# A change to a kernel

A Trainium2 kernel in raw Bass. Each change is traced through the code before it is run; then its result is given, and at the end why.

## The inputs

From the reference program:

~~~python
kernel_name = 'mk_xattn_ffn_d1_seqx_r4_4b1ec3'
~~~

The reference program's inputs, by name, type and shape:

~~~text
x: float32 [4, 512, 512]
ctx_512: float32 [4, 512, 128]
L0_xattn_Wq: float32 [128, 128]
L0_xattn_Wk: float32 [128, 128]
L0_xattn_gamma_raw: float32 []
L0_ffn_gate_w: float32 [8, 512]
L0_ffn_w1: float32 [8, 512, 352]
L0_ffn_w3: float32 [8, 512, 352]
L0_ffn_w2: float32 [8, 352, 512]
L0_ffn_sw1: float32 [512, 704]
L0_ffn_sw3: float32 [512, 704]
L0_ffn_sw2: float32 [704, 512]
~~~

## The kernel

This version passes the check below.

~~~python
from contextlib import ExitStack
import concourse.bass as bass
from concourse import mybir
ALU = mybir.AluOpType
ACT = mybir.ActivationFunctionType
F32 = mybir.dt.float32
BF16 = mybir.dt.bfloat16
I32 = mybir.dt.int32
AX = mybir.AxisListType
P = 128
B, N, DM = 4, 512, 512
DC = 128
HEADS, DH = 4, 32
TOPK_KEEP = int(N * 0.3)
NT = N // P
KC = DM // P
TT = B * NT
E, FI = 8, 352
FS = 2 * FI
SC = -(-FS // P)
FC = -(-FI // P)
SLOTS = 2
PAIRS = TT * P * SLOTS
ET = (PAIRS + E * (P - 1)) // P
HALVINGS = 24
LN_EPS = 1e-5
SIM_SCALE = 1.0 / (float(DH) ** 0.5 * HEADS)
def landed(j, par):
    return 8 * (j + 2 - par)
def chunk_rows(width, c):
    return min(P, width - c * P)
def build(nc, x, ctxt, wq, wk, gamma, gate_w, w1, w3, w2, sw1, sw3, sw2, out, z_dram, res_dram, y_dram):
    with ExitStack() as stack:
        def sb(name, shape, dt=F32):
            return stack.enter_context(nc.sbuf_tensor(name, shape, dt))
        def sem(name):
            return stack.enter_context(nc.semaphore(name))
        w1_sb = sb("w1_sb", [P, E * KC * FI])
        w3_sb = sb("w3_sb", [P, E * KC * FI])
        w2_sb = sb("w2_sb", [P, E * FC * DM])
        sw1_sb = sb("sw1_sb", [P, KC, FS])
        sw3_sb = sb("sw3_sb", [P, KC, FS])
        sw2_sb = sb("sw2_sb", [P, SC, DM])
        w1_v = w1_sb[:].rearrange("p (e k i) -> p e k i", e=E, k=KC)
        w3_v = w3_sb[:].rearrange("p (e k i) -> p e k i", e=E, k=KC)
        w2_v = w2_sb[:].rearrange("p (e c n) -> p e c n", e=E, c=FC)
        def over_w2(at, width):
            return w2_sb[:, at:at + width]
        x1 = [over_w2(i * NT * DM, NT * DM).rearrange("p (t n) -> p t n", t=NT) for i in range(2)]
        hgs = over_w2(2 * NT * DM, SC * N).rearrange("p (c n) -> p c n", c=SC)
        z = over_w2(2 * NT * DM + SC * N, NT * DM).rearrange("p (t n) -> p t n", t=NT)
        zT1 = over_w2(3 * NT * DM + SC * N, KC * N).rearrange("p (k n) -> p k n", k=KC)
        room = sb("room", [P, 8 * 1024])
        def in_room(at, width):
            return room[:, at:at + width]
        S = in_room(0, NT * N).rearrange("p (t n) -> p t n", t=NT)
        A = in_room(NT * N, NT * N).rearrange("p (t n) -> p t n", t=NT)
        zT0 = in_room(2 * NT * N, KC * N).rearrange("p (k n) -> p k n", k=KC)
        c_in = in_room(3 * NT * N, NT * DC).rearrange("p (t d) -> p t d", t=NT)
        cT = in_room(3 * NT * N + N, N)
        qT = in_room(3 * NT * N + 2 * N, N)
        kT = in_room(3 * NT * N + 3 * N, N)
        zT = [zT0, zT1]
        zg = [in_room(i * DM, DM) for i in range(2)]
        zgT = [in_room((2 + i) * DM, DM).rearrange("p (k n) -> p k n", k=KC) for i in range(2)]
        ysb = [in_room((4 + i) * DM, DM) for i in range(2)]
        esil = [in_room(6 * DM + i * FI, FI) for i in range(2)]
        ehg = [in_room(6 * DM + (2 + i) * FI, FI) for i in range(2)]
        hgT = [in_room(6 * DM + 4 * FI + i * FC * P, FC * P).rearrange("p (c n) -> p c n", c=FC) for i in range(2)]
        row0 = w1_sb[:, 0:TT * DM].rearrange("p (t n) -> p t n", t=TT)
        row1 = w3_sb[:, 0:TT * DM].rearrange("p (t n) -> p t n", t=TT)
        res = w2_sb[:, 0:TT * DM].rearrange("p (t n) -> p t n", t=TT)
        ident = sb("ident", [P, P])
        wqk = sw2_sb[:, 0, 0:2 * DC].rearrange("p (a d) -> p a d", a=2)
        wT = sb("wT", [P, 2, DC])
        gw_in = sw2_sb[0:E, 1, :]
        gwT = sb("gwT", [P, KC, E])
        ssil = over_w2(4 * NT * DM + SC * N, N)
        junk = sb("junk", [P, 2, N], mybir.dt.uint8)
        gam = sb("gam", [P, 4])
        pows = sb("pows", [P, HALVINGS + 1])
        wtab = sb("wtab", [P, HALVINGS + 1])
        big = sb("big", [P, 1])
        tD = sb("tD", [P, NT])
        cnt = sb("cnt", [P, NT])
        okc = sb("okc", [P, NT])
        thr = sb("thr", [P, NT])
        st1 = sb("st1", [P, NT, 6])
        mv1 = sb("mv1", [P, NT, 2])
        mv2 = sb("mv2", [P, NT, 2])
        sc1 = sb("sc1", [P, 3, NT])
        sc2 = sb("sc2", [P, 3, NT])
        mhalf = sb("mhalf", [P, NT])
        lg = sb("lg", [P, TT, E])
        ps = stack.enter_context(nc.psum_tensor("ps", [P, 8, 512], F32))
        def bank(i):
            return ps[:, i, :]
        sems = {}
        def sm(name):
            if name not in sems:
                sems[name] = sem(name)
            return sems[name]
        tables = 6 * DM + 4 * FI + 2 * FC * P
        rt = in_room(tables, 6 * TT * E).rearrange("p (a n) -> p a n", a=6)
        iota_e = sb("iota_e", [P, E])
        spare = 4 * NT * DM + SC * N + N
        iota_q = over_w2(spare, P)
        tri = over_w2(spare + P, P)
        ones = over_w2(spare + 2 * P, P)
        iota_j = over_w2(spare + 3 * P, ET)
        tok = sb("tok", [P, TT])
        r16 = sb("r16", [P, 12, TT])
        etab = sb("etab", [P, ET], I32)
        posi = sb("posi", [P, SLOTS, TT], I32)
        tables += 6 * TT * E
        qoh = [in_room(tables + i * P, P) for i in range(2)]
        joh = [in_room(tables + 2 * P + i * ET, ET) for i in range(2)]
        tables += 2 * P + 2 * ET
        e8 = in_room(tables, 6 * E).rearrange("p (a e) -> p a e", a=6)
        tables += 6 * E
        qi, ji = [in_room(tables + i * SLOTS * TT, SLOTS * TT).bitcast(I32).rearrange("p (s t) -> p s t", s=SLOTS) for i in range(2)]
        tokid = sb("tokid", [P, ET], I32)
        gidx = [sb(f"gidx{i}", [P, 1], I32) for i in range(2)]
        consts = sm("consts")
        wload = sm("wload")
        block = stack.enter_context(nc.Block())
        INV_T = 2
        HG0 = 4
        EZ, EH, EHT, EY = 0, 1, 5, 6
        def store_res(sp, b):
            sp.wait_ge(sm("y_added"), NT * (b + 1))
            sp.dma_start(res_dram[b * N:(b + 1) * N].rearrange("(t p) n -> p t n", p=P), x1[b % 2]).then_inc(sm("res_out"), 16)
        @block.sync
        def _(sp):
            sp.dma_start(wqk[:, 0, :], wq[:]).then_inc(sm("wq_in"), 16)
            sp.dma_start(wqk[:, 1, :], wk[:]).then_inc(sm("wq_in"), 16)
            sp.dma_start(gw_in, gate_w[:]).then_inc(sm("wq_in"), 16)
            sp.dma_start(gam[:, 0:1], gamma[:].broadcast_to([P, 1])).then_inc(sm("gamma_in"), 16)
            def load_batch(b):
                if b >= 1:
                    sp.wait_ge(sm("ctx_turned"), b)
                sp.dma_start(c_in, ctxt[b].rearrange("(t p) d -> p t d", p=P)).then_inc(sm(f"ctx_in{b % 2}"), 16)
                if b >= 2:
                    sp.wait_ge(sm("res_out"), 16 * (b - 1))
                sp.dma_start(x1[b % 2], x[b].rearrange("(t p) n -> p t n", p=P)).then_inc(sm(f"x_in{b % 2}"), 16)
            load_batch(0)
            sp.dma_start(sw1_sb[:], sw1.rearrange("(k p) i -> p k i", p=P)).then_inc(sm("sw1_in"), 16)
            sp.dma_start(sw3_sb[:], sw3.rearrange("(k p) i -> p k i", p=P)).then_inc(sm("sw1_in"), 16)
            load_batch(1)
            sp.wait_ge(sm("w_turned"), 1)
            full = FS // P
            sp.dma_start(sw2_sb[:, 0:full, :], sw2[0:full * P].rearrange("(c p) n -> p c n", p=P)).then_inc(sm("sw2_in"), 16)
            sp.dma_start(sw2_sb[0:FS - full * P, full, :], sw2[full * P:FS]).then_inc(sm("sw2_in"), 16)
            for e in range(E):
                sp.dma_start(w1_v[:, e], w1[e].rearrange("(k p) i -> p k i", p=P)).then_inc(wload, 16)
                sp.dma_start(w3_v[:, e], w3[e].rearrange("(k p) i -> p k i", p=P)).then_inc(wload, 16)
            for b in range(B):
                sp.wait_ge(sm("z_done"), NT * (b + 1))
                sp.dma_start(z_dram[b * N:(b + 1) * N].rearrange("(t p) n -> p t n", p=P), z).then_inc(sm("z_out"), 16)
                if b >= 1:
                    store_res(sp, b - 1)
                    if b + 1 < B:
                        load_batch(b + 1)
            store_res(sp, B - 1)
            sp.wait_ge(sm("res_out"), 16 * B)
            sp.wait_ge(sm("z_out"), 16 * B)
            sp.wait_ge(sm("tokid_made"), 1)
            fullf = FI // P
            for e in range(E):
                sp.dma_start(w2_v[:, e, 0:fullf, :], w2[e, 0:fullf * P].rearrange("(c p) n -> p c n", p=P)).then_inc(sm("w2_in"), 16)
                sp.dma_start(w2_v[0:FI - fullf * P, e, fullf, :], w2[e, fullf * P:FI]).then_inc(sm("w2_in"), 16)
            def store_y(j, par):
                sp.wait_ge(sm("y_done"), j + 1)
                sp.dma_start(y_dram[bass.ds(j, 1)].rearrange("a p n -> (a p) n"), ysb[par]).then_inc(sm(f"y_out{par}"), 16)
            for j in range(5):
                store_y(j, j % 2)
            with sp.Fori(5, ET - 1, 2) as j:
                store_y(j, 1)
                store_y(j + 1, 0)
            sp.wait_ge(sm("y_done"), ET)
            sp.wait_ge(sm("res_out"), 16 * B)
            for t in range(TT):
                sp.dma_start(res[:, t, :], res_dram[t * P:(t + 1) * P]).then_inc(sm("res_in"), 16)
            for t in range(TT):
                sp.wait_ge(sm("sum_done"), 2 * t + 2)
                sp.dma_start(out[t * P:(t + 1) * P], res[:, t, :]).then_inc(sm("out_done"), 16)
            sp.wait_ge(sm("out_done"), 16 * TT)
        @block.gpsimd
        def _(gp):
            made = [0]
            def const(ins):
                ins.then_inc(consts, 1)
                made[0] += 1
                gp.wait_ge(consts, made[0])
            const(gp.memset(ones, 1.0))
            const(gp.memset(mhalf[:], -0.5))
            for i in range(HALVINGS + 1):
                const(gp.memset(pows[:, i:i + 1], 2.0 ** -i))
            const(gp.affine_select(out=ident[:], in_=ones, compare_op=ALU.is_equal, fill=0.0, base=0,
                                   pattern=[[-1, P]], channel_multiplier=1))
            gp.sem_inc(sm("ident_made"), 1)
            const(gp.affine_select(out=tri, in_=ones, compare_op=ALU.is_gt, fill=0.0, base=0,
                                   pattern=[[1, P]], channel_multiplier=-1))
            const(gp.iota(iota_q, pattern=[[1, P]], base=0, channel_multiplier=0, allow_small_or_imprecise_dtypes=True))
            const(gp.iota(iota_j, pattern=[[1, ET]], base=0, channel_multiplier=0, allow_small_or_imprecise_dtypes=True))
            const(gp.iota(iota_e[:], pattern=[[1, E]], base=0, channel_multiplier=0, allow_small_or_imprecise_dtypes=True))
            const(gp.iota(tok[:], pattern=[[P, TT]], base=0, channel_multiplier=1, allow_small_or_imprecise_dtypes=True))
            gp.sem_inc(sm("consts_made"), 1)
            step = sm("pool_step")
            steps = [0]
            def link(ins):
                ins.then_inc(step, 1)
                steps[0] += 1
                gp.wait_ge(step, steps[0])
            def blend(b):
                gp.wait_ge(sm("stats1"), NT * (b + 1))
                gp.wait_ge(sm("gamma_made"), 1)
                link(gp.tensor_scalar(sc1[:, 0, :], mv1[:, :, 1], LN_EPS, None, ALU.add))
                link(gp.tensor_tensor(sc1[:, 1, :], sc1[:, 0, :], mhalf[:], ALU.pow))
                link(gp.tensor_scalar(sc1[:, 0, :], sc1[:, 1, :], gam[:, 2:3], None, ALU.mult))
                link(gp.tensor_tensor(sc1[:, 1, :], sc1[:, 0, :], mv1[:, :, 0], ALU.mult))
                link(gp.tensor_scalar(sc1[:, 2, :], sc1[:, 1, :], -1.0, None, ALU.mult))
                link(gp.tensor_scalar(sc1[:, 0, :], sc1[:, 0, :], 1.0, None, ALU.add))
                for t in range(NT):
                    gp.tensor_scalar(x1[b % 2][:, t, :], x1[b % 2][:, t, :], sc1[:, 0, t:t + 1], sc1[:, 2, t:t + 1],
                                     ALU.mult, ALU.add).then_inc(sm("blended"), 1)
            def normed(b):
                gp.wait_ge(sm("stats2"), NT * (b + 1))
                link(gp.tensor_scalar(sc2[:, 0, :], mv2[:, :, 1], LN_EPS, None, ALU.add))
                link(gp.tensor_tensor(sc2[:, 1, :], sc2[:, 0, :], mhalf[:], ALU.pow))
                link(gp.tensor_tensor(sc2[:, 0, :], sc2[:, 1, :], mv2[:, :, 0], ALU.mult))
                link(gp.tensor_scalar(sc2[:, 2, :], sc2[:, 0, :], -1.0, None, ALU.mult))
                if b >= 1:
                    gp.wait_ge(sm("z_out"), 16 * b)
                    gp.wait_ge(sm("z_turned"), KC * b)
                for t in range(NT):
                    gp.tensor_scalar(z[:, t, :], x1[b % 2][:, t, :], sc2[:, 1, t:t + 1], sc2[:, 2, t:t + 1],
                                     ALU.mult, ALU.add).then_inc(sm("z_done"), 1)
            for b in range(B):
                blend(b)
                normed(b)
            gp.wait_ge(sm("z_out"), 16 * B)
            gp.wait_ge(sm("tokid_made"), 1)
            gp.wait_ge(sm("attn_idle"), 1)
            def gather(j, par, first):
                if not first:
                    gp.wait_ge(sm(f"gathered{par}"), landed(j - 2, par))
                    gp.sem_inc(sm("pool_pass"), 1)
                gp.tensor_copy(gidx[par][:], tokid[:, bass.ds(j, 1)]).then_inc(sm("gidx_made"), 1)
                if not first:
                    gp.wait_ge(sm("zg_turned"), j - 1)
                    gp.sem_inc(sm("pool_pass"), 1)
                gp.wait_ge(sm("gidx_made"), j + 1)
                gp.sem_inc(sm("pool_pass"), 1)
                gp.indirect_dma_start(out=zg[par], out_offset=None, in_=z_dram[:],
                                      in_offset=bass.IndirectOffsetOnAxis(ap=gidx[par][:], axis=0)).then_inc(sm(f"gathered{par}"), 16)
            for j in range(3):
                gather(j, j % 2, j < 2)
            with gp.Fori(3, ET - 1, 2) as j:
                gather(j, 1, False)
                gather(j + 1, 0, False)
            for par in range(2):
                gp.wait_ge(sm(f"y_out{par}"), landed(ET - 1 - (ET - 1 - par) % 2, par))
            gp.wait_ge(sm("e_up"), ET)
            for t in range(TT):
                for s, row in ((0, row0), (1, row1)):
                    gp.indirect_dma_start(out=row[:, t, :], out_offset=None, in_=y_dram.rearrange("j p n -> (j p) n"),
                                          in_offset=bass.IndirectOffsetOnAxis(ap=posi[:, s, t:t + 1], axis=0)).then_inc(sm(f"rows_in{t}"), 16)
        ACT_TILES = {True: 2, False: 3}
        def split_tiles(b):
            n = ACT_TILES[b == 0]
            return list(range(NT - n)), list(range(NT - n, NT))
        AT_STEP = [2, 4, 4, 4, 4, 3, 3]
        def halving_range(s):
            return range(sum(AT_STEP[:s]), sum(AT_STEP[:s + 1])) if s < len(AT_STEP) else []
        def counted(b, i):
            before = sum(len(split_tiles(c)[1]) for c in range(b)) * HALVINGS
            return before + (i + 1) * len(split_tiles(b)[1])
        @block.scalar
        def _(act):
            act.wait_ge(sm("gamma_in"), 16)
            act.activation(gam[:, 1:2], gam[:, 0:1], ACT.Tanh, scale=0.5).then_inc(sm("gamma_tanh"), 1)
            act.wait_ge(sm("w_psum"), 1)
            act.copy(wT[:], ps[:, 0, 0:2 * DC].rearrange("p (a d) -> p a d", a=2)).then_inc(sm("w_ev"), 1)
            act.copy(gwT[:], ps[:, 1, 0:KC * E].rearrange("p (k e) -> p k e", e=E)).then_inc(sm("w_ev"), 1)
            def project(b):
                act.wait_ge(sm("ctx_turned"), b + 1)
                if b:
                    act.wait_ge(sm("qk_made"), 2 * b)
                act.copy(cT, bank(0)).then_inc(sm("cT_done"), 1)
                act.wait_ge(sm("qk_made"), 2 * b + 1)
                if b:
                    act.wait_ge(sm("sim_made"), NT * b)
                act.copy(qT, bank(1)).then_inc(sm("qk_done"), 1)
                act.wait_ge(sm("qk_made"), 2 * b + 2)
                act.copy(kT, bank(2)).then_inc(sm("qk_done"), 1)
                for t in range(NT):
                    act.wait_ge(sm("sim_made"), NT * b + t + 1)
                    if b:
                        act.wait_ge(sm("masked"), NT * b)
                    act.activation(S[:, t, :], bank((t + 3) % 4), ACT.Identity, scale=SIM_SCALE).then_inc(sm("sim_done"), 1)
                act.wait_ge(sm("sim_done"), NT * (b + 1))
                if b:
                    act.wait_ge(sm("a_turned"), NT * b)
                for t in range(NT):
                    act.activation(A[:, t, :], S[:, t, :], ACT.Tanh, scale=0.5).then_inc(sm("tanh_done"), 1)
            def count(b, i):
                act.wait_ge(sm("tA_set"), HALVINGS * b + i + 1)
                for t in split_tiles(b)[1]:
                    act.activation(bank(t), S[:, t, :], ACT.Sign, bias=tD[:, t:t + 1], scale=-1.0,
                                   accum_out=cnt[:, t:t + 1]).then_inc(sm("counted"), 1)
            def turn_z(b):
                for k in range(KC):
                    act.wait_ge(sm("z_turned"), KC * b + k + 1)
                    if b >= 2:
                        act.wait_ge(sm("s_up"), SC * (b - 1))
                    act.copy(zT[b % 2][:, k, :], bank(k)).then_inc(sm("zT_done"), 1)
            def silu(b, c):
                m = chunk_rows(FS, c)
                g = SC * b + c
                act.wait_ge(sm("s_up"), g + 1)
                if g >= 1:
                    act.wait_ge(sm("hg_done"), g)
                act.activation(ssil[0:m], bank(HG0 + 2 * (c % 2))[0:m], ACT.Silu).then_inc(sm("silu_done"), 1)
            project(0)
            for i in range(HALVINGS):
                count(0, i)
            turn_z(0)
            for b in range(B):
                if b + 1 < B:
                    project(b + 1)
                for s in range(SC + NT):
                    if s < SC:
                        silu(b, s)
                    if b + 1 < B:
                        for i in halving_range(s):
                            count(b + 1, i)
                    elif s == 0:
                        act.wait_ge(sm("lg_shifted"), 1)
                        act.activation(rt[:, 1, :], rt[:, 0, :], ACT.Exp).then_inc(sm("lg_exp"), 1)
                if b + 1 < B:
                    turn_z(b + 1)
            def silu_e(j, par):
                act.wait_ge(sm("e_up"), j + 1)
                act.activation(esil[par], bank(EH + 2 * par)[:, 0:FI], ACT.Silu).then_inc(sm("e_silu"), 1)
            def zg_ev(j, par):
                act.wait_ge(sm("zg_turned"), j + 1)
                act.copy(zgT[par], bank(EZ).rearrange("p (k n) -> p k n", k=KC)).then_inc(sm("zgT_done"), 1)
            def hgT_ev(j, par):
                act.wait_ge(sm("e_hturned"), j + 1)
                act.copy(hgT[par][:, 0:FC - 1, :], bank(EHT)[:, 0:(FC - 1) * P].rearrange("p (c n) -> p c n", n=P)).then_inc(sm("hgT_done"), 1)
                last = chunk_rows(FI, FC - 1)
                act.copy(hgT[par][0:last, FC - 1, :], bank(EHT)[0:last, (FC - 1) * P:FC * P]).then_inc(sm("hgT_done"), 1)
            def e_step(s, par, lo=True):
                if not isinstance(s, int) or s < ET:
                    if not isinstance(s, int) or s >= 2:
                        act.wait_ge(sm("e_hg"), s - 1)
                    silu_e(s, par)
                if not isinstance(s, int) or s + 1 < ET:
                    if not isinstance(s, int) or s >= 1:
                        act.wait_ge(sm("e_up"), s)
                    zg_ev(s + 1, 1 - par)
                if not isinstance(s, int) or 1 <= s <= ET:
                    if not isinstance(s, int) or s >= 3:
                        act.wait_ge(sm("e_down"), s - 2)
                    hgT_ev(s - 1, 1 - par)
            zg_ev(0, 0)
            for s in range(5):
                e_step(s, s % 2)
            with act.Fori(5, ET - 2, 2) as s:
                e_step(s, 1)
                e_step(s + 1, 0)
            for s in range(ET - 2, ET + 2):
                e_step(s, s % 2)
        @block.vector
        def _(dve):
            step = sm("dve_step")
            steps = [0]
            def link(ins):
                ins.then_inc(step, 1)
                steps[0] += 1
                dve.wait_ge(step, steps[0])
            def follow(ins):
                ins.then_inc(step, 1)
                steps[0] += 1
            def settle():
                dve.wait_ge(step, steps[0])
            dve.wait_ge(sm("gamma_tanh"), 1)
            link(dve.tensor_scalar(gam[:, 2:3], gam[:, 1:2], -0.5, 0.5, ALU.mult, ALU.add))
            dve.tensor_scalar(gam[:, 3:4], gam[:, 1:2], 0.125, 0.125, ALU.mult, ALU.add).then_inc(sm("gamma_made"), 1)
            def stats1(b):
                dve.wait_ge(sm(f"x_in{b % 2}"), 16 * (b // 2 + 1))
                for t in range(NT):
                    link(dve.bn_stats(st1[:, t, :], x1[b % 2][:, t, :]))
                    dve.bn_aggr(mv1[:, t, :], st1[:, t, :]).then_inc(sm("stats1"), 1)
            def open_range(b):
                dve.wait_ge(sm("sim_done"), NT * (b + 1))
                dve.wait_ge(sm("consts_made"), 1)
                link(dve.tensor_reduce(big[:], S, AX.XY, ALU.max, apply_absolute_value=True))
                link(dve.tensor_scalar(big[:].bitcast(I32), big[:].bitcast(I32), 0x7F800000, None, ALU.bitwise_and))
                link(dve.tensor_scalar(wtab[:], pows[:], big[:, 0:1], 2.0, ALU.mult, ALU.mult))
                dve.memset(tD[:], 0.0).then_inc(sm("t_zero"), 1)
                dve.wait_ge(sm("t_zero"), b + 1)
                dve.sem_inc(sm("tA_set"), 1)
            def halve(b, i):
                dt, at = split_tiles(b)
                for t in dt:
                    follow(dve.tensor_scalar(junk[:, t, :], S[:, t, :], tD[:, t:t + 1], None, ALU.is_ge, ALU.add,
                                             accum_out=cnt[:, t:t + 1]))
                settle()
                d = slice(dt[0], dt[-1] + 1)
                a = slice(at[0], at[-1] + 1)
                link(dve.tensor_scalar(okc[:, d], cnt[:, d], float(TOPK_KEEP), -0.5, ALU.is_ge, ALU.add))
                link(dve.scalar_tensor_tensor(tD[:, d], okc[:, d], wtab[:, i:i + 1], tD[:, d], ALU.mult, ALU.add))
                dve.wait_ge(sm("counted"), counted(b, i))
                link(dve.tensor_scalar(okc[:, a], cnt[:, a], float(N - 2 * TOPK_KEEP), -0.5, ALU.is_le, ALU.add))
                ins = dve.scalar_tensor_tensor(tD[:, a], okc[:, a], wtab[:, i:i + 1], tD[:, a], ALU.mult, ALU.add)
                if i + 1 < HALVINGS:
                    ins.then_inc(sm("tA_set"), 1)
                else:
                    link(ins)
            def mask(b):
                link(dve.tensor_scalar(thr[:], tD[:], wtab[:, HALVINGS:HALVINGS + 1], None, ALU.subtract))
                for t in range(NT):
                    link(dve.tensor_scalar(S[:, t, :], S[:, t, :], thr[:, t:t + 1], None, ALU.is_ge))
                    dve.wait_ge(sm("tanh_done"), NT * b + t + 1)
                    dve.scalar_tensor_tensor(A[:, t, :], A[:, t, :], 1.0, S[:, t, :], ALU.add, ALU.mult).then_inc(sm("masked"), 1)
                dve.wait_ge(sm("masked"), NT * (b + 1))
                for t in range(NT):
                    dve.wait_ge(sm("blended"), NT * b + t + 1)
                    follow(dve.scalar_tensor_tensor(x1[b % 2][:, t, :], A[:, t, :], gam[:, 3:4], x1[b % 2][:, t, :], ALU.mult, ALU.add))
                settle()
            def join(b):
                for t in range(NT):
                    dve.wait_ge(sm("a_turned"), NT * b + t + 1)
                    dve.scalar_tensor_tensor(x1[b % 2][:, t, :], bank(t), gam[:, 3:4], x1[b % 2][:, t, :], ALU.mult, ALU.add).then_inc(sm("joined"), 1)
                for t in range(NT):
                    dve.wait_ge(sm("joined"), NT * b + t + 1)
                    link(dve.bn_stats(st1[:, t, :], x1[b % 2][:, t, :]))
                    dve.bn_aggr(mv2[:, t, :], st1[:, t, :]).then_inc(sm("stats2"), 1)
            def logits(b):
                dve.wait_ge(sm("lg_made"), b + 1)
                dve.tensor_copy(lg[:, b * NT:(b + 1) * NT, :], bank(0)[:, 0:NT * E].rearrange("p (t e) -> p t e", e=E)).then_inc(sm("lg_done"), 1)
            def hidden(b, c):
                m = chunk_rows(FS, c)
                dve.wait_ge(sm("silu_done"), SC * b + c + 1)
                if b:
                    dve.wait_ge(sm("s_down"), NT * b)
                dve.tensor_tensor(hgs[0:m, c, :], ssil[0:m], bank(HG0 + 2 * (c % 2) + 1)[0:m], ALU.mult).then_inc(sm("hg_done"), 1)
            def add_y(b, t):
                dve.wait_ge(sm("s_down"), NT * b + t + 1)
                dve.wait_ge(sm("z_done"), NT * (b + 1))
                dve.tensor_tensor(x1[b % 2][:, t, :], bank(HG0 + t), x1[b % 2][:, t, :], ALU.add).then_inc(sm("y_added"), 1)
            def v(i):
                return rt[:, i, :].rearrange("p (t e) -> p t e", e=E)
            def over_e(ap):
                return ap.unsqueeze(2).broadcast_to([P, TT, E])
            def over_t(ap, n=TT):
                return ap.unsqueeze(1).broadcast_to([P, n, E])
            W0, W1, POS0, POS1, Q0, J0 = 0, 1, 2, 3, 4, 6
            def route_a():
                dve.wait_ge(sm("lg_done"), B)
                link(dve.tensor_reduce(r16[:, 8, :], lg[:], AX.X, ALU.max))
                dve.tensor_tensor(v(0), lg[:], over_e(r16[:, 8, :]), ALU.subtract).then_inc(sm("lg_shifted"), 1)
            def first_of(prob, best, oh, tmp):
                link(dve.tensor_tensor(v(tmp), v(prob), over_e(best), ALU.is_equal))
                link(dve.tensor_scalar(v(tmp), v(tmp), -float(E), float(E), ALU.mult, ALU.add))
                link(dve.tensor_tensor(v(tmp), v(tmp), over_t(iota_e[:]), ALU.add))
                link(dve.tensor_reduce(r16[:, 9, :], v(tmp), AX.X, ALU.min))
                link(dve.tensor_tensor(v(oh), over_t(iota_e[:]), over_e(r16[:, 9, :]), ALU.is_equal))
            def route_b():
                dve.wait_ge(sm("lg_exp"), 1)
                link(dve.tensor_reduce(r16[:, 8, :], v(1), AX.X, ALU.add))
                link(dve.reciprocal(r16[:, 9, :], r16[:, 8, :]))
                link(dve.tensor_tensor(v(0), v(1), over_e(r16[:, 9, :]), ALU.mult))
                link(dve.tensor_reduce(r16[:, 10, :], v(0), AX.X, ALU.max))
                first_of(0, r16[:, 10, :], 2, 1)
                link(dve.tensor_scalar(v(1), v(2), -2.0, None, ALU.mult))
                link(dve.tensor_tensor(v(0), v(0), v(1), ALU.add))
                link(dve.tensor_reduce(r16[:, 11, :], v(0), AX.X, ALU.max))
                first_of(0, r16[:, 11, :], 3, 1)
                link(dve.tensor_tensor(r16[:, 8, :], r16[:, 10, :], r16[:, 11, :], ALU.add))
                link(dve.reciprocal(r16[:, 9, :], r16[:, 8, :]))
                link(dve.tensor_tensor(r16[:, W0, :], r16[:, 10, :], r16[:, 9, :], ALU.mult))
                link(dve.tensor_tensor(r16[:, W1, :], r16[:, 11, :], r16[:, 9, :], ALU.mult))
                dve.tensor_tensor(v(0), v(2), v(3), ALU.add).then_inc(sm("chosen"), 1)
            def route_c():
                dve.wait_ge(sm("ranked"), 1)
                T = v(1)
                link(dve.tensor_copy(T, bank(1)[:, 0:TT * E].rearrange("p (t e) -> p t e", e=E)))
                a, b_ = v(4), v(5)
                link(dve.tensor_copy(a, T))
                d = 1
                while d < TT:
                    link(dve.tensor_copy(b_[:, 0:d, :], a[:, 0:d, :]))
                    link(dve.tensor_tensor(b_[:, d:TT, :], a[:, d:TT, :], a[:, 0:TT - d, :], ALU.add))
                    a, b_ = b_, a
                    d *= 2
                link(dve.tensor_copy(e8[:, 0, :], a[:, TT - 1, :]))
                link(dve.tensor_tensor(T, a, T, ALU.subtract))
                lim = b_
                link(dve.tensor_scalar(r16[:, 8, :], iota_j[:, 0:TT], float(P), None, ALU.mult))
                link(dve.tensor_tensor(lim, over_t(e8[:, 0, :]), over_e(r16[:, 8, :]), ALU.is_gt))
                link(dve.tensor_reduce(e8[:, 1, :], lim.rearrange("p t e -> p e t"), AX.X, ALU.add))
                src, dst, d = 1, 2, 1
                while d < E:
                    link(dve.tensor_copy(e8[:, dst, 0:d], e8[:, src, 0:d]))
                    link(dve.tensor_tensor(e8[:, dst, d:E], e8[:, src, d:E], e8[:, src, 0:E - d], ALU.add))
                    src, dst = dst, (3 if dst == 2 else 2)
                    d *= 2
                link(dve.tensor_tensor(e8[:, 4, :], e8[:, src, :], e8[:, 1, :], ALU.subtract))
                link(dve.tensor_scalar(e8[:, 4, :], e8[:, 4, :], float(P), None, ALU.mult))
                link(dve.memset(joh[0], 0.0))
                for e in range(E):
                    link(dve.scalar_tensor_tensor(joh[0], iota_j, e8[:, src, e:e + 1], joh[0], ALU.is_ge, ALU.add))
                link(dve.tensor_scalar(joh[0], joh[0], float(E - 1), None, ALU.min))
                dve.tensor_copy(etab[:], joh[0]).then_inc(sm("etab_made"), 1)
                link(dve.tensor_tensor(T, T, over_t(e8[:, 4, :]), ALU.add))
                link(dve.tensor_tensor(T, T, bank(0)[:, 0:TT * E].rearrange("p (t e) -> p t e", e=E), ALU.add))
                for s in range(SLOTS):
                    link(dve.tensor_tensor(v(4), T, v(2 + s), ALU.mult))
                    link(dve.tensor_reduce(r16[:, POS0 + s, :], v(4), AX.X, ALU.add))
                link(dve.tensor_copy(posi[:], r16[:, POS0:POS0 + SLOTS, :]))
                link(dve.tensor_scalar(qi, posi[:], P - 1, None, ALU.bitwise_and))
                link(dve.tensor_scalar(ji, posi[:], P.bit_length() - 1, None, ALU.logical_shift_right))
                link(dve.tensor_copy(r16[:, Q0:Q0 + SLOTS, :], qi))
                link(dve.tensor_copy(r16[:, J0:J0 + SLOTS, :], ji))
            def invert(c):
                s, t = c // TT, c % TT
                if c >= 2:
                    dve.wait_ge(sm("inv_used"), c - 1)
                else:
                    dve.wait_ge(sm("etab_made"), 1)
                dve.tensor_scalar(qoh[c % 2], iota_q, r16[:, Q0 + s, t:t + 1], None, ALU.is_equal).then_inc(sm("inv_made"), 1)
                dve.tensor_scalar(joh[c % 2], iota_j, r16[:, J0 + s, t:t + 1], tok[:, t:t + 1], ALU.is_equal, ALU.mult).then_inc(sm("inv_made"), 1)
            stats1(0)
            open_range(0)
            for i in range(HALVINGS):
                halve(0, i)
            mask(0)
            join(0)
            logits(0)
            for b in range(B):
                if b + 1 < B:
                    stats1(b + 1)
                    open_range(b + 1)
                for s in range(SC + NT):
                    if s < SC:
                        hidden(b, s)
                    else:
                        add_y(b, s - SC)
                    if b + 1 < B:
                        for i in halving_range(s):
                            halve(b + 1, i)
                        if s == 6:
                            mask(b + 1)
                        if s == 7:
                            join(b + 1)
                    else:
                        if s == 0:
                            route_a()
                        if s == 1:
                            route_b()
                        if s == 4:
                            route_c()
                        if s >= 5:
                            for c in range(SLOTS * TT * (s - 5) // 5, SLOTS * TT * (s - 4) // 5):
                                invert(c)
                if b + 1 < B:
                    logits(b + 1)
            dve.wait_ge(sm("inv_used"), SLOTS * TT)
            dve.tensor_copy(tokid[:], bank(INV_T)[:, 0:ET]).then_inc(sm("tokid_made"), 1)
            def e_step(s, par):
                reg = not isinstance(s, int)
                if reg or s < ET:
                    if reg or s >= 2:
                        dve.wait_ge(sm("e_hturned"), s - 1)
                    dve.wait_ge(sm("e_silu"), s + 1)
                    dve.tensor_tensor(ehg[par], esil[par], bank(EH + 2 * par + 1)[:, 0:FI], ALU.mult).then_inc(sm("e_hg"), 1)
                if reg or s >= 2:
                    if reg or s >= 4:
                        dve.wait_ge(sm(f"y_out{par}"), landed(s - 4, par))
                    dve.wait_ge(sm("e_down"), s - 1)
                    dve.tensor_copy(ysb[par], bank(EY + par)).then_inc(sm("y_done"), 1)
            for s in range(5):
                e_step(s, s % 2)
            with dve.Fori(5, ET - 2, 2) as s:
                e_step(s, 1)
                e_step(s + 1, 0)
            for s in range(ET - 2, ET + 2):
                e_step(s, s % 2)
            for t in range(TT):
                dve.wait_ge(sm("res_in"), 16 * TT)
                dve.wait_ge(sm(f"rows_in{t}"), 16 * SLOTS)
                dve.scalar_tensor_tensor(res[:, t, :], row0[:, t, :], r16[:, W0, t:t + 1], res[:, t, :], ALU.mult, ALU.add).then_inc(sm("sum_done"), 1)
                dve.wait_ge(sm("sum_done"), 2 * t + 1)
                dve.scalar_tensor_tensor(res[:, t, :], row1[:, t, :], r16[:, W1, t:t + 1], res[:, t, :], ALU.mult, ALU.add).then_inc(sm("sum_done"), 1)
        @block.tensor
        def _(pe):
            pe.wait_ge(sm("ident_made"), 1)
            pe.wait_ge(sm("wq_in"), 48)
            for a in range(2):
                pe.transpose(ps[:, 0, a * DC:(a + 1) * DC], wqk[:, a, :], ident[:])
            for k in range(KC):
                ins = pe.transpose(ps[:, 1, k * E:(k + 1) * E], gw_in[:, k * P:(k + 1) * P], ident[0:E, 0:E])
            ins.then_inc(sm("w_psum"), 1)
            pe.wait_ge(sm("w_ev"), 2)
            pe.sem_inc(sm("w_turned"), 1)
            def similar(b):
                if b:
                    pe.wait_ge(sm("lg_done"), b)
                    pe.wait_ge(sm("zT_done"), KC * b)
                pe.wait_ge(sm(f"ctx_in{b % 2}"), 16 * (b // 2 + 1))
                for t in range(NT):
                    ins = pe.transpose(bank(0)[:, t * P:(t + 1) * P], c_in[:, t, :], ident[:])
                ins.then_inc(sm("ctx_turned"), 1)
                pe.wait_ge(sm("cT_done"), b + 1)
                for a in range(2):
                    pe.matmul(bank(1 + a), wT[:, a, :], cT, start=True, stop=True).then_inc(sm("qk_made"), 1)
                pe.wait_ge(sm("qk_done"), 2 * (b + 1))
                for t in range(NT):
                    pe.matmul(bank((t + 3) % 4), qT[:, t * P:(t + 1) * P], kT, start=True, stop=True).then_inc(sm("sim_made"), 1)
            def turn_a(b):
                pe.wait_ge(sm("masked"), NT * (b + 1))
                for t in range(NT):
                    for j in range(NT):
                        ins = pe.transpose(bank(t)[:, j * P:(j + 1) * P], A[:, j, t * P:(t + 1) * P], ident[:])
                    ins.then_inc(sm("a_turned"), 1)
            def turn_z(b):
                pe.wait_ge(sm("z_done"), NT * (b + 1))
                for k in range(KC):
                    for t in range(NT):
                        ins = pe.transpose(bank(k)[:, t * P:(t + 1) * P], z[:, t, k * P:(k + 1) * P], ident[:])
                    ins.then_inc(sm("z_turned"), 1)
                pe.wait_ge(sm("zT_done"), KC * (b + 1))
                for t in range(NT):
                    for k in range(KC):
                        ins = pe.matmul(bank(0)[:, t * E:(t + 1) * E], zT[b % 2][:, k, t * P:(t + 1) * P], gwT[:, k, :],
                                        start=(k == 0), stop=(k == KC - 1))
                ins.then_inc(sm("lg_made"), 1)
            def shared_up(b, c):
                m = chunk_rows(FS, c)
                if c >= 2:
                    pe.wait_ge(sm("hg_done"), SC * b + c - 1)
                elif b:
                    pe.wait_ge(sm("y_added"), NT * b)
                for a, w in ((0, sw1_sb), (1, sw3_sb)):
                    for k in range(KC):
                        ins = pe.matmul(bank(HG0 + 2 * (c % 2) + a)[0:m], w[:, k, c * P:c * P + m], zT[b % 2][:, k, :],
                                        start=(k == 0), stop=(k == KC - 1))
                ins.then_inc(sm("s_up"), 1)
            def shared_down(b, t):
                pe.wait_ge(sm("hg_done"), SC * (b + 1))
                for c in range(SC):
                    m = chunk_rows(FS, c)
                    ins = pe.matmul(bank(HG0 + t), hgs[0:m, c, t * P:(t + 1) * P], sw2_sb[0:m, c, :],
                                    start=(c == 0), stop=(c == SC - 1))
                ins.then_inc(sm("s_down"), 1)
            def invert(c):
                pe.wait_ge(sm("inv_made"), 2 * c + 2)
                pe.matmul(bank(INV_T)[:, 0:ET], qoh[c % 2], joh[c % 2], start=(c == 0), stop=(c == SLOTS * TT - 1)).then_inc(sm("inv_used"), 1)
            similar(0)
            turn_a(0)
            turn_z(0)
            pe.wait_ge(sm("sw1_in"), 32)
            for b in range(B):
                if b + 1 < B:
                    similar(b + 1)
                for s in range(SC + NT):
                    if s < SC:
                        shared_up(b, s)
                    else:
                        if b == 0 and s == SC:
                            pe.wait_ge(sm("sw2_in"), 32)
                        shared_down(b, s - SC)
                    if b + 1 < B:
                        if s == 7:
                            turn_a(b + 1)
                    else:
                        if s == 2:
                            pe.wait_ge(sm("chosen"), 1)
                            pe.matmul(bank(0)[:, 0:TT * E], tri, rt[:, 0, :], start=True, stop=True)
                            pe.matmul(bank(1)[:, 0:TT * E], ones, rt[:, 0, :], start=True, stop=True).then_inc(sm("ranked"), 1)
                        if s >= 6:
                            for c in range(SLOTS * TT * (s - 6) // 5, SLOTS * TT * (s - 5) // 5):
                                invert(c)
                if b + 1 < B:
                    turn_z(b + 1)
            for c in range(SLOTS * TT * 4 // 5, SLOTS * TT):
                invert(c)
            pe.sem_inc(sm("attn_idle"), 1)
            def turn_rows(j, par):
                pe.wait_ge(sm(f"gathered{par}"), landed(j, par))
                for k in range(KC):
                    ins = pe.transpose(bank(EZ)[:, k * P:(k + 1) * P], zg[par][:, k * P:(k + 1) * P], ident[:])
                ins.then_inc(sm("zg_turned"), 1)
            def up(j, par):
                e = pe.value_load(etab[0:1, bass.ds(j, 1)], min_val=0, max_val=E - 1)
                pe.wait_ge(sm("zgT_done"), j + 1)
                for a, w in ((0, w1_v), (1, w3_v)):
                    for k in range(KC):
                        ins = pe.matmul(bank(EH + 2 * par + a)[:, 0:FI], zgT[par][:, k, :],
                                        w[:, bass.ds(e, 1), k, :].rearrange("p a i -> p (a i)"),
                                        start=(k == 0), stop=(k == KC - 1))
                ins.then_inc(sm("e_up"), 1)
            def turn_hidden(j, par):
                pe.wait_ge(sm("e_hg"), j + 1)
                for c in range(FC):
                    m = chunk_rows(FI, c)
                    ins = pe.transpose(bank(EHT)[0:m, c * P:(c + 1) * P], ehg[par][:, c * P:c * P + m], ident[:])
                ins.then_inc(sm("e_hturned"), 1)
            def down(j, par):
                e = pe.value_load(etab[0:1, bass.ds(j, 1)], min_val=0, max_val=E - 1)
                pe.wait_ge(sm("hgT_done"), 2 * j + 2)
                for c in range(FC):
                    m = chunk_rows(FI, c)
                    ins = pe.matmul(bank(EY + par), hgT[par][0:m, c, :],
                                    w2_v[0:m, bass.ds(e, 1), c, :].rearrange("p a n -> p (a n)"),
                                    start=(c == 0), stop=(c == FC - 1))
                ins.then_inc(sm("e_down"), 1)
            def e_step(s, par):
                reg = not isinstance(s, int)
                if reg or s < ET:
                    if reg or s >= 2:
                        pe.wait_ge(sm("e_hg"), s - 1)
                    up(s, par)
                if reg or s + 1 < ET:
                    turn_rows(s + 1, 1 - par)
                if reg or 1 <= s <= ET:
                    if reg or s >= 2:
                        pe.wait_ge(sm("hgT_done"), 2 * (s - 1))
                    turn_hidden(s - 1, 1 - par)
                if reg or s >= 2:
                    if not reg and s == 2:
                        pe.wait_ge(sm("w2_in"), 32 * E)
                    if reg or s >= 4:
                        pe.wait_ge(sm("y_done"), s - 3)
                    down(s - 2, par)
            pe.wait_ge(sm("etab_made"), 1)
            pe.wait_ge(wload, 32 * E)
            turn_rows(0, 0)
            for s in range(5):
                e_step(s, s % 2)
            with pe.Fori(5, ET - 2, 2) as s:
                e_step(s, 1)
                e_step(s + 1, 0)
            for s in range(ET - 2, ET + 2):
                e_step(s, s % 2)
_W = ["L0_ffn_gate_w", "L0_ffn_w1", "L0_ffn_w3", "L0_ffn_w2", "L0_ffn_sw1", "L0_ffn_sw3", "L0_ffn_sw2"]
def kernel(**inputs):
    import numpy as _np
    import concourse.bacc as _bacc
    from concourse.bass_utils import run_bass_kernel_spmd as _run
    nc = _bacc.Bacc("TRN2", target_bir_lowering=False, num_devices=1)
    arrays, args = {}, []
    for name in ["x", "ctx_512", "L0_xattn_Wq", "L0_xattn_Wk", "L0_xattn_gamma_raw"] + _W:
        a = _np.ascontiguousarray(inputs[name])
        if a.ndim == 0:
            a = a.reshape(1, 1)
        arrays[f"in_{name}"] = a
        args.append(nc.dram_tensor(f"in_{name}", a.shape, F32, kind="ExternalInput").ap())
    args.append(nc.dram_tensor("out_0", (TT * P, DM), F32, kind="ExternalOutput").ap())
    args.append(nc.dram_tensor("z_rows", (TT * P, DM), F32, kind="Internal").ap())
    args.append(nc.dram_tensor("res_rows", (TT * P, DM), F32, kind="Internal").ap())
    args.append(nc.dram_tensor("y_rows", (ET, P, DM), F32, kind="Internal").ap())
    build(nc, *args)
    r = _run(nc, [arrays], core_ids=[0])
    return r.results[0]["out_0"].reshape(B, N, DM)
~~~

## The check

Each version is built for the chip and then run in the instruction-level simulator with its race detector on. The run must end, and the outputs must be finite and agree with the reference within bounds. A version can fail by a data race, a semaphore race, a deadlock, NaN or inf, wrong values, a read of memory that it has not written, or a refusal by the build. The simulator fills memory that was never written with NaN and refuses most reads of bytes that still belong to an earlier tile.

## Change 1, to the kernel above

~~~diff
--- before.py
+++ after.py
@@ -7,6 +7,7 @@
 BF16 = mybir.dt.bfloat16
 I32 = mybir.dt.int32
 AX = mybir.AxisListType
+RMAX = bass.bass_isa.ReduceOp.max
 P = 128
 B, N, DM = 4, 512, 512
 DC = 128
@@ -22,7 +23,9 @@
 SLOTS = 2
 PAIRS = TT * P * SLOTS
 ET = (PAIRS + E * (P - 1)) // P
-HALVINGS = 24
+HALVINGS = 12
+BITS = 24
+RANKS = 8
 LN_EPS = 1e-5
 SIM_SCALE = 1.0 / (float(DH) ** 0.5 * HEADS)
 def landed(j, par):
@@ -78,13 +81,17 @@
         ssil = over_w2(4 * NT * DM + SC * N, N)
         junk = sb("junk", [P, 2, N], mybir.dt.uint8)
         gam = sb("gam", [P, 4])
-        pows = sb("pows", [P, HALVINGS + 1])
-        wtab = sb("wtab", [P, HALVINGS + 1])
+        pows = sb("pows", [P, BITS + 1])
+        wtab = sb("wtab", [P, BITS + 1])
         big = sb("big", [P, 1])
         tD = sb("tD", [P, NT])
         cnt = sb("cnt", [P, NT])
         okc = sb("okc", [P, NT])
         thr = sb("thr", [P, NT])
+        top8 = sb("top8", [P, NT, RANKS])
+        oh8 = sb("oh8", [P, NT, RANKS])
+        missed = sb("missed", [P, 2])
+        redo = sb("redo", [1, 1], I32)
         st1 = sb("st1", [P, NT, 6])
         mv1 = sb("mv1", [P, NT, 2])
         mv2 = sb("mv2", [P, NT, 2])
@@ -194,7 +201,7 @@
                 gp.wait_ge(consts, made[0])
             const(gp.memset(ones, 1.0))
             const(gp.memset(mhalf[:], -0.5))
-            for i in range(HALVINGS + 1):
+            for i in range(BITS + 1):
                 const(gp.memset(pows[:, i:i + 1], 2.0 ** -i))
             const(gp.affine_select(out=ident[:], in_=ones, compare_op=ALU.is_equal, fill=0.0, base=0,
                                    pattern=[[-1, P]], channel_multiplier=1))
@@ -236,8 +243,12 @@
                 for t in range(NT):
                     gp.tensor_scalar(z[:, t, :], x1[b % 2][:, t, :], sc2[:, 1, t:t + 1], sc2[:, 2, t:t + 1],
                                      ALU.mult, ALU.add).then_inc(sm("z_done"), 1)
+            def find_missed(b):
+                gp.wait_ge(sm("missed_set"), b + 1)
+                gp.partition_all_reduce(missed[:, 1:2], missed[:, 0:1], P, RMAX).then_inc(sm("missed_any"), 1)
             for b in range(B):
                 blend(b)
+                find_missed(b)
                 normed(b)
             gp.wait_ge(sm("z_out"), 16 * B)
             gp.wait_ge(sm("tokid_made"), 1)
@@ -266,11 +277,11 @@
                 for s, row in ((0, row0), (1, row1)):
                     gp.indirect_dma_start(out=row[:, t, :], out_offset=None, in_=y_dram.rearrange("j p n -> (j p) n"),
                                           in_offset=bass.IndirectOffsetOnAxis(ap=posi[:, s, t:t + 1], axis=0)).then_inc(sm(f"rows_in{t}"), 16)
-        ACT_TILES = {True: 2, False: 3}
+        ACT_TILES = {True: 2, False: 2}
         def split_tiles(b):
             n = ACT_TILES[b == 0]
             return list(range(NT - n)), list(range(NT - n, NT))
-        AT_STEP = [2, 4, 4, 4, 4, 3, 3]
+        AT_STEP = [3, 3, 3, 3]
         def halving_range(s):
             return range(sum(AT_STEP[:s]), sum(AT_STEP[:s + 1])) if s < len(AT_STEP) else []
         def counted(b, i):
@@ -299,10 +310,15 @@
                     if b:
                         act.wait_ge(sm("masked"), NT * b)
                     act.activation(S[:, t, :], bank((t + 3) % 4), ACT.Identity, scale=SIM_SCALE).then_inc(sm("sim_done"), 1)
-                act.wait_ge(sm("sim_done"), NT * (b + 1))
+            def lift(b):
+                act.wait_ge(sm("tA_set"), HALVINGS * b + 1)
                 if b:
                     act.wait_ge(sm("a_turned"), NT * b)
                 for t in range(NT):
+                    act.activation(A[:, t, :], S[:, t, :], ACT.Identity, bias=wtab[:, 0:1]).then_inc(sm("lifted"), 1)
+            def tanh(b):
+                for t in range(NT):
+                    act.wait_ge(sm("top_done"), NT * b + t + 1)
                     act.activation(A[:, t, :], S[:, t, :], ACT.Tanh, scale=0.5).then_inc(sm("tanh_done"), 1)
             def count(b, i):
                 act.wait_ge(sm("tA_set"), HALVINGS * b + i + 1)
@@ -325,6 +341,9 @@
             project(0)
             for i in range(HALVINGS):
                 count(0, i)
+                if i == 0:
+                    lift(0)
+            tanh(0)
             turn_z(0)
             for b in range(B):
                 if b + 1 < B:
@@ -335,6 +354,10 @@
                     if b + 1 < B:
                         for i in halving_range(s):
                             count(b + 1, i)
+                            if i == 0:
+                                lift(b + 1)
+                        if s == 5:
+                            tanh(b + 1)
                     elif s == 0:
                         act.wait_ge(sm("lg_shifted"), 1)
                         act.activation(rt[:, 1, :], rt[:, 0, :], ACT.Exp).then_inc(sm("lg_exp"), 1)
@@ -419,12 +442,55 @@
                     ins.then_inc(sm("tA_set"), 1)
                 else:
                     link(ins)
+            def pick(b):
+                link(dve.tensor_scalar(thr[:], tD[:], wtab[:, HALVINGS:HALVINGS + 1], None, ALU.add))
+                for t in range(NT):
+                    follow(dve.tensor_scalar(bank(t), S[:, t, :], thr[:, t:t + 1], None, ALU.is_lt, ALU.add,
+                                             accum_out=cnt[:, t:t + 1]))
+                settle()
+                for t in range(NT):
+                    dve.wait_ge(sm("lifted"), NT * b + t + 1)
+                    follow(dve.tensor_tensor(A[:, t, :], bank(t), A[:, t, :], ALU.mult))
+                settle()
+                for t in range(NT):
+                    dve.max(top8[:, t, :], A[:, t, :]).then_inc(sm("top_done"), 1)
+                link(dve.tensor_scalar(okc[:], cnt[:], float(TOPK_KEEP - N - 1), None, ALU.add))
+                link(dve.tensor_tensor(oh8[:], iota_e[:].unsqueeze(1).broadcast_to([P, NT, RANKS]),
+                                       okc[:].unsqueeze(2).broadcast_to([P, NT, RANKS]), ALU.is_equal))
+                link(dve.tensor_reduce(missed[:, 0:1], oh8[:], AX.XY, ALU.add))
+                dve.tensor_scalar(missed[:, 0:1], missed[:, 0:1], float(NT), None, ALU.is_lt).then_inc(sm("missed_set"), 1)
+                dve.wait_ge(sm("top_done"), NT * (b + 1))
+                link(dve.tensor_tensor(oh8[:], oh8[:], top8[:], ALU.mult))
+                link(dve.tensor_reduce(thr[:], oh8[:], AX.X, ALU.add))
+                link(dve.tensor_scalar(thr[:], thr[:], wtab[:, 0:1], wtab[:, BITS:BITS + 1], ALU.subtract, ALU.subtract))
+                dve.wait_ge(sm("missed_any"), b + 1)
+                link(dve.tensor_copy(redo[:], missed[0:1, 1:2]))
+                any_missed = dve.value_load(redo[0:1, 0:1], min_val=0, max_val=1)
+                per = NT + 2
+                base = (per * (BITS - HALVINGS) + 1) * b
+                with dve.If(any_missed > 0):
+                    with dve.Fori(HALVINGS, BITS) as i:
+                        for t in range(NT):
+                            dve.tensor_scalar(bank(t), S[:, t, :], tD[:, t:t + 1], None, ALU.is_ge, ALU.add,
+                                              accum_out=cnt[:, t:t + 1]).then_inc(sm("redone"), 1)
+                        dve.wait_ge(sm("redone"), base + NT + (i - HALVINGS) * per)
+                        dve.tensor_scalar(okc[:], cnt[:], float(TOPK_KEEP), -0.5, ALU.is_ge, ALU.add).then_inc(sm("redone"), 1)
+                        dve.wait_ge(sm("redone"), base + NT + 1 + (i - HALVINGS) * per)
+                        dve.scalar_tensor_tensor(tD[:], okc[:], wtab[:, bass.ds(i, 1)], tD[:], ALU.mult, ALU.add).then_inc(sm("redone"), 1)
+                        dve.wait_ge(sm("redone"), base + NT + 2 + (i - HALVINGS) * per)
+                        dve.sem_inc(sm("dve_pass"), 1)
+                    dve.tensor_scalar(thr[:], tD[:], wtab[:, BITS:BITS + 1], None, ALU.subtract).then_inc(sm("redone"), 1)
+                    dve.wait_ge(sm("redone"), base + per * (BITS - HALVINGS) + 1)
+                    dve.sem_inc(sm("dve_pass"), 1)
+                with dve.Else():
+                    dve.sem_inc(sm("redone"), per * (BITS - HALVINGS) + 1)
             def mask(b):
-                link(dve.tensor_scalar(thr[:], tD[:], wtab[:, HALVINGS:HALVINGS + 1], None, ALU.subtract))
-                for t in range(NT):
-                    link(dve.tensor_scalar(S[:, t, :], S[:, t, :], thr[:, t:t + 1], None, ALU.is_ge))
+                for t in range(NT):
+                    follow(dve.tensor_scalar(bank(t), S[:, t, :], thr[:, t:t + 1], None, ALU.is_ge))
+                settle()
+                for t in range(NT):
                     dve.wait_ge(sm("tanh_done"), NT * b + t + 1)
-                    dve.scalar_tensor_tensor(A[:, t, :], A[:, t, :], 1.0, S[:, t, :], ALU.add, ALU.mult).then_inc(sm("masked"), 1)
+                    dve.scalar_tensor_tensor(A[:, t, :], A[:, t, :], 1.0, bank(t), ALU.add, ALU.mult).then_inc(sm("masked"), 1)
                 dve.wait_ge(sm("masked"), NT * (b + 1))
                 for t in range(NT):
                     dve.wait_ge(sm("blended"), NT * b + t + 1)
@@ -537,6 +603,7 @@
             open_range(0)
             for i in range(HALVINGS):
                 halve(0, i)
+            pick(0)
             mask(0)
             join(0)
             logits(0)
@@ -552,7 +619,9 @@
                     if b + 1 < B:
                         for i in halving_range(s):
                             halve(b + 1, i)
-                        if s == 6:
+                        if s == 4:
+                            pick(b + 1)
+                        if s == 5:
                             mask(b + 1)
                         if s == 7:
                             join(b + 1)
@@ -674,7 +743,7 @@
                             pe.wait_ge(sm("sw2_in"), 32)
                         shared_down(b, s - SC)
                     if b + 1 < B:
-                        if s == 7:
+                        if s == 6:
                             turn_a(b + 1)
                     else:
                         if s == 2:
~~~

### Trace

**Step 1. The diff, hunk by hunk.**
- `RMAX` names a reduce operation.
- `HALVINGS` goes 24 → 12; `BITS = 24` and `RANKS = 8` are new.
- `pows`/`wtab` keep 25 columns. New buffers: `top8`, `oh8` [P,4,8], `missed` [P,2], `redo` [1,1] I32.
- The `pows` memsets cover `BITS + 1` columns.
- Pool: `find_missed(b)` between `blend` and `normed`; `missed_set`, `missed_any`.
- `ACT_TILES` is 2 for every batch; `AT_STEP = [3,3,3,3]`.
- Scalar: the tanh loop leaves `project`; `lift` (A, S, `wtab`, `lifted`) and `tanh` (`top_done`) are new, with their call sites.
- Vector: `pick` (banks 0-3, A, `top8`, `thr`, If/Else, `redone`, `dve_pass`); `mask` writes banks instead of S.
- Vector calls: `pick` at s 4, `mask` at s 5. PE: `turn_a` at s 6 instead of 7.

**Step 2. Space.** The large tensors come to 45056·2 + 49152 + 22528 + 12288 + 32768 = 206848 bytes. `ident`, `wT`, `gwT` and `junk` bring 209536. The old small ones, unpadded, reach 211916. The new ones add 128+128+8+4 = 268, giving 212184 against about 212,800. With every small tensor rounded to 32 bytes the total is about 212512. It fits, with roughly 300 bytes to spare.

**Step 3. Halving counts.** `AT_STEP` sums to 12, so s 0..3 cover i = 0..11. Each batch gives `tA_set` one increment in `open_range` and 11 in `halve`, 12 in all. `count(b,i)` waits for 12b+i+1: batch 0 first waits 1, last 12; batch 1 first waits 13. `counted(1,0)` = 2·12+2 = 26, and the Scalar engine has posted 24+2. With dt = [0,1], `junk[:, t]` stays inside its two rows.

**Step 4. Is the threshold right?** `wtab[i]` = 2·big·2^-i and |S| < 2·big. After 12 halvings the K-th value lies within tD ± wtab[12]. `thr` = tD + wtab[12] is the upper end. `cnt` holds #(S < upper), so the zero-based rank below it is K−(N−cnt)−1, which is `cnt + (TOPK_KEEP - N - 1)`. This is compared with `iota_e`, 0..7, whose width E = 8 equals RANKS; `consts_made` was awaited.

**Step 5. Does the lift lose bits?** S + 2·big lies below 4·big, where one ulp is big·2^-22, so the rounding error is at most big·2^-23. `wtab[:, 24]` is exactly big·2^-23. After both subtractions `thr` ≤ S of the K-th value, and `is_ge` keeps it. Lifted values are positive, so masked zeros cannot outrank them. The old final half-width was the same wtab[24].

**Step 6. More than 8 values in the window?** The window is big·2^-10 wide; for spread-out scores about one value is expected. A miss, or a rank of −1 from a Sign tie, makes the one-hot sum below 4 and selects the redo branch.

**Step 7. A's hazards.** `lift(b)` writes A after `tA_set` ≥ 12b+1 and `a_turned` ≥ 4b. PE reads of the previous A are covered. The Vector engine's previous reads of A, adding into x1, were settled before `open_range(b)`. Does the lost `sim_done` wait matter? `open_range` waits `sim_done` ≥ 4(b+1) before raising `tA_set`, so S is complete. `pick` waits `lifted` per tile, multiplies, settles, then `dve.max(...).then_inc(sm("top_done"), 1)`; `tanh` waits for it tile by tile. `mask` waits `tanh_done`.

**Step 8. `wtab` and S.** The Scalar engine reads `wtab[:, 0:1]` after `tA_set`; the next `open_range` rewrites it after `lifted` was awaited. S is now only read until `project(b+1)`, whose copies wait `masked` ≥ 4b; `masked` follows the settled S comparisons and the tanh waits.

**Step 9. Banks 0-3.** The Trainium skill's PSUM page makes any two engines in one bank and quadrant a collision. Before `pick`, PE's similarities were drained (`sim_done`), and the Scalar engine's junk writes to banks 2 and 3 were awaited through `counted`. Afterwards the Scalar engine works on banks 4-7 until `turn_z`. `turn_a` waits `masked` ≥ 4(b+1), after the last bank read in `mask`. Then `join` reads after `a_turned`. The hidden and down work uses banks 4-7. No overlap appears.

**Step 10. Operand rules.** `tensor_tensor(A, bank(t), A)` and the mask's `scalar_tensor_tensor` have one PSUM input each. Bank outputs are fp32. The all-reduce touches SBUF only.

**Step 11. Vector chains within `pick`.** `thr` is linked, the `cnt` passes settled, `okc`, `oh8` and the reduce linked. The in-place `missed` compare posts `missed_set`. `top8` is awaited by `top_done` ≥ 4(b+1) before use. `redo` is linked before `value_load`.

**Step 12. Pool.** `find_missed(b)` waits `missed_set` ≥ b+1; `blend(b)` needs `stats1(b)` and `gamma_made`, both posted earlier. The next writer of `missed[:, 0:1]` comes after `missed_any`, and the next Pool write of column 1 follows `missed_set`, after `redo` was copied. Ordered both ways.

**Step 13. `redone`.** One trip adds 4+1+1 = 6. At i = 12 the waits are base+4, +5, +6; at i = 18, base+40, 41, 42; at i = 23, base+70, 71, 72; then 73. Else adds 6·12+1 = 73, and base = 73b. Both paths agree. No other engine waits on it, and `dve_step` is untouched inside the branch, so its static count holds.

**Step 14. Cycle search, b = 0 with batch 1.** Vector at s 4: `hidden(0,4)`, then `pick(1)`, which needs `lifted` (Scalar at s 0) and Pool. Scalar at s 5: `silu(0,5)` needs `hg_done` 5, posted before `pick`; then `tanh(1)` needs `top_done`. Vector at s 5: `hidden(0,5)`, then `mask(1)`. PE at s 6: `shared_down(0,0)` needs `hg_done` 6, then `turn_a` needs `masked` 8, both from Vector s 5. Vector at s 6 needs `s_down` 1, already issued by PE. At s 7 `add_y` needs the second `s_down`, and `join` needs `a_turned`. There is no cycle. In batch 0's prologue, `tanh(0)` sits before `turn_z(0)`, which matches.

**Step 15. Builder forms.** `dve.If`/`dve.Else`, `partition_all_reduce` with those arguments, and `wtab[:, bass.ds(i, 1)]` as a register-addressed pointer scalar are new here. The Trainium skill does not say whether the last is refused. The printed lines show no contradiction with a stated rule.

**Step 16. Weighing.** No fault is found in order, counts, banks or arithmetic. The riskiest new access is the Scalar engine's tanh overwrite of A while the maxima are read; `act.wait_ge(sm("top_done"), NT * b + t + 1)` closes it. The residual risk is a build refusal of the new forms, then the narrow space margin. The forecast is a pass.

Verdict before the run: it passes the check (chance of passing: 77 in 100).

### Result

The version passed the check.

## Why change 1 passed

A near version failed with a data race:

~~~text
RaceCondition: Single-core race (core 0)
WRITE(room) without proper synchronization with prior op READ(room) which is Activation instruction #39, but this WRITE is only synchronized with Activation instructions through #38.
Prior Instruction I-649 : ACT Activation wait:S[top_done]>=1 out=[dt.float32@room_set+2048:[[8192, 128], [1, 512]]] in=[dt.float32@room_set:[[8192, 128], [1, 512]], 0, 0.5, 0] func=ActivationFunctionType.Tanh  update:S[tanh_done]++1
[cut]
~~~

From that version to this one:

~~~diff
--- before.py
+++ after.py
@@ -487,7 +487,9 @@
             def mask(b):
                 for t in range(NT):
-                    link(dve.tensor_scalar(S[:, t, :], S[:, t, :], thr[:, t:t + 1], None, ALU.is_ge))
+                    follow(dve.tensor_scalar(bank(t), S[:, t, :], thr[:, t:t + 1], None, ALU.is_ge))
+                settle()
+                for t in range(NT):
                     dve.wait_ge(sm("tanh_done"), NT * b + t + 1)
-                    dve.scalar_tensor_tensor(A[:, t, :], A[:, t, :], 1.0, S[:, t, :], ALU.add, ALU.mult).then_inc(sm("masked"), 1)
+                    dve.scalar_tensor_tensor(A[:, t, :], A[:, t, :], 1.0, bank(t), ALU.add, ALU.mult).then_inc(sm("masked"), 1)
                 dve.wait_ge(sm("masked"), NT * (b + 1))
                 for t in range(NT):
~~~

It could most easily have broken at S, because the change moves the Scalar engine's Tanh read of S behind `top_done`, to the end of the search. The near version's `mask` began with `dve.tensor_scalar(S[:, t, :], S[:, t, :], thr[:, t:t + 1], None, ALU.is_ge)` and waited for `tanh_done` only afterwards. Its message names the pair: a write of `room` against Activation #39, the Tanh with `wait:S[top_done]>=1` reading `room_set` at offset 0, which is S tile 0. The writer was ordered only through Activation #38.

Here the comparison goes to `bank(t)`, so `mask` does not write S. `mask` overwrites A only after `tanh_done`. The next write of S, in `project`, waits for `masked` of every tile of the previous batch, and each `masked` follows that tile's `tanh_done` wait.

The first kernel also wrote S before its `tanh_done` wait. There the Tanhs stood in `project`, ahead of the counts on the same engine. The Vector engine's `counted` waits covered them, since the skill's PSUM page makes the ScalarE queue strict FIFO.

The deciding rule comes from the message: an overwrite must be ordered after the other engine's earlier read.

On a chip. No chip run of this version is shown, and a pass in the simulator leaves that open.

The trace in hindsight. The forecast was right. Step 8 decided it: "S is now only read until `project(b+1)`", with the comparison moved to the banks; step 7 adds the Tanh order for A. One number in step 8 is false: "whose copies wait `masked` ≥ 4b". In `project(b+1)` the wait is `NT * (b + 1)`, so 4(b+1); 4b belongs to `project(b)`. Step 16 ranked the overwrite of A as riskiest, while the near version broke on S. The pass settles step 15's doubt about the builder forms and step 2's space margin. Step 6's expectation of about one value in the window is a guess about the data, and whether the redo branch ran is not shown.

To carry over. When a read on one engine is moved later, recheck every in-place write of that buffer on other engines: the write needs a wait covering the read's new place, or another destination.
